# A change to a kernel

A Trainium2 kernel in raw Bass for eight cores. Each change is traced through the code before it is run; then its result is given, and at the end why.

## The inputs

From the reference program:

~~~python
kernel_name = 'mk_metaformer_d1_conv_nchw512_42a2f5'
~~~

The reference program's inputs, by name, type and shape, before any split over the cores:

~~~text
x: float32 [16, 512, 32, 32]
L0_conv_w_qkv: float32 [1536, 512]
L0_conv_w_proj: float32 [512, 512]
L0_conv_b_proj: float32 [512]
L0_ffn_fc1_w: float32 [2048, 512]
L0_ffn_fc1_b: float32 [2048]
L0_ffn_fc2_w: float32 [256, 2048]
L0_ffn_fc2_b: float32 [256]
~~~

## The kernel

This version passes the check below. Parts that the changes do not touch are left out, as marked.

~~~python
from contextlib import ExitStack
import concourse.bass as bass
from concourse import mybir
F32 = mybir.dt.float32
F32R = mybir.dt.float32r
F16 = mybir.dt.float16
I32 = mybir.dt.int32
ALU = mybir.AluOpType
ACT = mybir.ActivationFunctionType
AX = mybir.AxisListType
P = 128
CORES = 8
B_ALL = 16
B = B_ALL // CORES
C = 512
C_BITS = 9
J = C // P
N = 1024
H = N // 2
HD = 64
HEADS = C // HD
PAIRS = HEADS // 2
CHUNKS = N // P
HID = 2048
G = HID // P
M2 = C // 2
MT = M2 // P
T2 = N // 2
TAPS = 4
ROWS = J + 2
FIRST = 4
FT = N // FIRST
QUARTERS = 4
QH = HID // QUARTERS
UNITS = QUARTERS * MT
DEPTH = 3
SCRATCH = 1024
WARM_UP, WARM_MEAN, WARM_SPREAD = 11, 6, 10
DIRECT = 2
LN_C_EPS = 1e-6
LN_T_EPS = 1e-5
X_SCALE = 1024.0
E_SCALE = 32768.0
V_SCALE = 2.0 ** -19
LAG = 3
RING = 4
Q_PART, V_PART, K_PART = range(3)
COLUMN = {K_PART: C, Q_PART: 0, V_PART: 2 * C}
TAP_STEP = {1: 1, 3: 2, 4: 3}
K_SLOT = (CHUNKS, CHUNKS + 1, CHUNKS + 2, CHUNKS + 5)
M_SLOT = CHUNKS + 3
O_SLOT = CHUNKS + 6
MLP_SUM, MLP_MEAN, MLP_CENTRE, MLP_SQUARE, MLP_KEEP = 2, 5, (5, 6), (6, 7), 7
MLP_SQ_SUM, MLP_SQ_SPLIT, MLP_VAR, MLP_GUESS, MLP_BAND, MLP_LOW = 7, 8, 10, 9, (10, 11), 12
MLP_GAIN, MLP_GAIN_ROWS = (13, 15), (13, 14, 15, 16)
MLP_W1_HIGH, MLP_W2_HIGH, MLP_W2_LOW = (3, 5), 1, 1
class Count:
    def __init__(self, sem, per):
        self.sem, self.per = sem, per
    def at(self, b, n):
        return b * self.per + n
def wait(eng, count, b, n):
    if b >= 0:
        eng.wait_ge(count.sem, count.at(b, n))
def half(h):
    return slice(h * H, h * H + H)
def first_part(q):
    return slice(q * FT, q * FT + FT)
def rows(k):
    return slice(2 * k, 2 * k + 2)
def split3(nc, out, a_hi, a_lo, b_hi, b_lo, start, stop, skip=False):
    nc.tensor.matmul(out, a_hi, b_hi, start=start, stop=False, skip_group_check=skip)
    nc.tensor.matmul(out, a_hi, b_lo, start=False, stop=False, skip_group_check=skip)
    return nc.tensor.matmul(out, a_lo, b_hi, start=False, stop=stop, skip_group_check=skip)
class NormSems:
    def __init__(self, nc, ctx, tag):
        def sem(name):
            return ctx.enter_context(nc.semaphore(f"{name}_{tag}"))
# ... lines 79 to 93 left out
def program(nc, x_in, ident_dram, wqkv_dram, wproj_dram, bproj_dram, fc1_dram, fc1b_dram, coef_dram, fc2_dram, fc2b_dram, out):
# ... lines 95 to 98 left out
    def tensors(ctx):
        def sb(name, shape, dt=F32):
            return ctx.enter_context(nc.sbuf_tensor(name, shape, dt))
        return sb
    with base:
# ... lines 104 to 136 left out
            staged = sb("staged", [P, 2 * J * C])
# ... lines 138 to 141 left out
        with attn:
# ... lines 143 to 148 left out
            wq_hi = sb("wq_hi", [P, J, 3 * C], F16)
            wq_lo = sb("wq_lo", [P, J, 3 * C], F16)
            xn_hi = sb("xn_hi", [P, J, N], F16)
            xn_lo = sb("xn_lo", [P, J, N], F16)
# ... lines 153 to 177 left out
        def by_rows(ap):
            return ap.rearrange("p (j n) -> p j n", j=J)
        stage = {
            K_PART: by_rows(staged[:, 0:J * C]),
            Q_PART: by_rows(staged[:, J * C:2 * J * C]),
            V_PART: staged_v[:, :, :],
        }
        squares0 = [by_rows(early[:, q, :]) for q in range(FIRST)]
# ... lines 186 to 200 left out
        ring = [base.enter_context(nc.psum_tensor(f"ring{i}", [P, 2, H], F32)) for i in range(3)]
        qv_bank = base.enter_context(nc.psum_tensor("qv_bank", [P, PAIRS, P], F32))
        nbank = base.enter_context(nc.psum_tensor("norm_bank", [P, H], F32))
# ... lines 204 to 206 left out
        obank = [[ring[2][:, m, :] for m in range(MT)], [nbank[:, :], qv_flat]]
        spread_max = {Q_PART: ring[2][:, 0, 0:P], V_PART: ring[2][:, 1, FT:FT + P], K_PART: qv_flat[:, FT:FT + P]}
        mean0 = [nbank[:, 0:FT], qv_flat[:, 0:FT], nbank[:, 0:FT], ring[2][:, 1, 0:FT]]
        var0 = [nbank[:, 0:FT], qv_flat[:, 0:FT], nbank[:, 0:FT], nbank[:, 0:FT]]
        guess_row = (r0[:, :], r_sq[:, :])
        guess_rows = [guess_row, (run[:, half(0)], run[:, half(1)])]
        def first_guess_row(q):
            return r0[:, first_part(q % 2)], r_sq[:, first_part(q % 2)]
        def chunk_banks(t):
            return ring[t % 3][:, 0, :], ring[t % 3][:, 1, :]
        def k_bank(j):
            return ring[K_SLOT[j] % 3]
        def m_bank(p):
            return ring[(M_SLOT + p // 2) % 3][:, p % 2, :]
        def o_bank(j):
            return ring[(O_SLOT + j) % 3]
        def flat(bank):
            return bank[:, :, :].rearrange("p a n -> p (a n)")
        def sem(name):
            return base.enter_context(nc.semaphore(name))
        def cnt(name, per):
            return Count(sem(name), per)
# ... lines 229 to 241 left out
        w_bits = sem("w_bits")
        w_scaled = sem("w_scaled")
        w_hi_r = [sem(f"w_hi_ready{part}") for part in range(3)]
        w_lo_r = [sem(f"w_lo_ready{part}") for part in range(3)]
        tap0, tap = sem("first_taps"), sem("taps_added")
        w1_hi_r, w1_lo_r = sem("w1_hi_ready"), sem("w1_lo_ready")
# ... lines 248 to 298 left out
        z_r = [sem(f"z_ready{b}") for b in range(B)]
        def scale(part, column):
            return small[:, part, column:column + 1]
        def un_scale(part):
            return scale(part, 3)
        block = base.enter_context(nc.Block())
        @block.sync
        def _(sp):
            def load_weights(part, k=None):
                col, js = slice(COLUMN[part], COLUMN[part] + C), slice(0, J) if k is None else rows(k)
                sp.dma_start(stage[part][:, js, :], wqkv_dram[:, js, col]).then_inc(wq2_in if k else w_in[part], 16)
            def load_first(q):
                sp.dma_start(xb[:, 0, :, first_part(q)], x_dram[0][:, :, first_part(q)]).then_inc(x0_in[q], 16)
            load_first(0)
            for k in range(2):
                load_weights(Q_PART, k)
            sp.dma_start(ident[:, :], ident_dram).then_inc(ident_in, 16)
            load_weights(V_PART)
            for q in range(1, FIRST):
                load_first(q)
            load_weights(K_PART)
            sp.dma_start(xb[:, 1, :, :], x_dram[1]).then_inc(x1_in, 16)
            for to, source in ((wp[:, :, :], wproj_dram), (bproj[:, :], bproj_dram), (fc1b[:, :], fc1b_dram),
                               (fc2b[:, :], fc2b_dram), (coef[:, :, :], coef_dram)):
                sp.dma_start(to, source).then_inc(small_in, 16)
            for u in range(UNITS):
                n, m = divmod(u, MT)
# ... lines 326 to 337 left out
        def _(pool):
# ... lines 339 to 343 left out
            def pair_rows(x, added):
                add(pair_sum[:, :, :], x[:, 0:2], x[:, 2:4], ALU.add).then_inc(added, 1)
            def split_sum(norm, h, added, summed):
                if norm is t0:
                    pool.wait_ge(added, 3 * h + 1)
                    add(total[:, :], pair_sum[:, 0, :], pair_sum[:, 1, :], ALU.add).then_inc(added, 1)
                    pool.wait_ge(added, 3 * h + 3)
                else:
                    pool.wait_ge(added, 2 * h + 1)
                    add(total[:, :], pair_sum[:, 0, :], pair_sum[:, 1, :], ALU.add)
                    add(sum_hi[:, h, :], pair_sum[:, 0, :], pair_sum[:, 1, :], ALU.add).then_inc(added, 1)
                    pool.wait_ge(added, 2 * h + 2)
                add(sum_lo[:, h, :], total[:, :], sum_hi[:, h, :].bitcast(F32), ALU.subtract).then_inc(summed, 1)
            def channel_pair(norm, x, h):
                pair_rows(x[:, :, half(h)], norm.added)
            def channel_sum(norm, h):
                if norm is t0:
                    pool.wait_ge(n1.var, h + 1)
                split_sum(norm, h, norm.added, norm.summed)
            def square_pair(norm, sq, h):
                pool.wait_ge(norm.squared, 2 * h + 2)
                pair_rows(sq[h], norm.sq_added)
            def square_sum(norm, h):
                pool.wait_ge(norm.mean, h + 1)
                split_sum(norm, h, norm.sq_added, norm.sq_summed)
            def k_low(b, j):
                wait(pool, ek_hi_r, b, j + 1)
                add(ek_lo[:, j, :], e_tmp[:, j % 2, :], ek_hi[:, j, :].bitcast(F32),
                    ALU.subtract).then_inc(ek_lo_r.sem, 1)
            def w1_low(q):
                s = slice(q * QH, q * QH + QH)
                pool.wait_ge(w1_hi_r, q + 1)
                add(w1_lo[:, :, s], w1[:, :, s], w1_hi[:, :, s].bitcast(F32), ALU.subtract).then_inc(w1_lo_r, 1)
            def v_low(b, t):
                wait(pool, vn_hi_r, b, t + 1)
                add(vn_lo[:, t % DEPTH, :], vn[:, t % 2, :], vn_hi[:, t % DEPTH, :],
                    ALU.subtract).then_inc(vn_lo_r.sem, 1)
            def first_sum(q):
                pool.wait_ge(x0_in[q], 16)
                pool.wait_ge(xlo0, 2)
                add(pair0[:, q], xb[:, 0, 0:2, first_part(q)], xb[:, 0, 2:4, first_part(q)],
                    ALU.add).then_inc(added0[q], 1)
                pool.wait_ge(added0[q], 1)
                add(total0[:, 0, q, :], pair0[:, q, 0, :], pair0[:, q, 1, :], ALU.add).then_inc(added0[q], 1)
            def first_square_sum(q):
                pool.wait_ge(n0.squared, q + 1)
                add(pair0[:, q], squares0[q][:, 0:2, :], squares0[q][:, 2:4, :], ALU.add).then_inc(n0.sq_added, 1)
                pool.wait_ge(n0.sq_added, 2 * (q - DIRECT) + 1)
                add(total0[:, 1, q, :], pair0[:, q, 0, :], pair0[:, q, 1, :], ALU.add).then_inc(n0.sq_added, 1)
            def first_low(q):
                for k in range(2):
                    pool.wait_ge(xhi0, 2 * q + k + 1)
                    add(xn_lo[:, rows(k), first_part(q)], xc[:, rows(k), first_part(q)],
                        xn_hi[:, rows(k), first_part(q)], ALU.subtract).then_inc(xlo0, 1)
            def channel_pairs(b, h):
                norm = (t0, t1)[b]
                pool.wait_ge(norm.centred, 2 * h + 2)
                if b == 0:
                    pool.wait_ge(xlo1, 2)
                else:
                    pool.wait_ge(t1.sq_summed, 2)
                add(pairs[b][:, :, half(h)], xb[:, b, 0:4:2, half(h)], xb[:, b, 1:4:2, half(h)],
                    ALU.add).then_inc(paired.sem, 1)
            def keep(b, m):
                wait(pool, kept_band, b, m + 1)
                wait(pool, quaded, b, 2)
                pool.wait_ge((t0, t1)[b].meaned, 2)
                add(pairs[b][:, m, :].rearrange("p (t s) -> p t s", s=2),
                    quad[b][:, m, :].unsqueeze(2).broadcast_to((P, T2, 2)),
                    mean_row[b].rearrange("p (t s) -> p t s", s=2), ALU.add).then_inc(kept.sem, 1)
            def z_add(b, j):
                if b == 0:
                    pool.wait_ge(merged, j // 2 + 1)
                else:
                    wait(pool, kept, b, j // 2 + 1)
                wait(pool, x_gained, b, 3 + j // 2)
                add(xb[:, b, j, :], xb[:, b, j, :], pairs[b][:, j // 2, :], ALU.add).then_inc((z_r[0], z_base)[b], 1)
            for q in range(DIRECT, FIRST):
                first_sum(q)
            first_low(1)
            for q in range(DIRECT, FIRST):
                first_square_sum(q)
            for t in range(CHUNKS):
                if t:
                    v_low(0, t - 1)
                if t == 2:
                    first_low(2)
                if t in (3, 5):
                    pool.wait_ge(x1_in, 16)
                    channel_pair(n1, xb[:, 1, :, :], t // 2 - 1)
                    channel_sum(n1, t // 2 - 1)
                if t == 4:
                    first_low(3)
            square_pair(n1, sq_c1, 0)
            square_sum(n1, 0)
            v_low(0, CHUNKS - 1)
            square_pair(n1, sq_c1, 1)
            square_sum(n1, 1)
            for j in range(3):
                k_low(0, j)
            wait(pool, x1_r, 0, J)
            channel_pair(t0, xb[:, 0, :, :], 0)
            channel_sum(t0, 0)
            for t in range(1, CHUNKS):
                v_low(1, t - 1)
                if t == 1:
                    channel_pair(t0, xb[:, 0, :, :], 1)
                if t == 2:
                    channel_sum(t0, 1)
                if t in (3, 5):
                    square_pair(t0, sq_t0, t // 2 - 1)
                if t in (4, 6):
# ... lines 456 to 487 left out
        def _(act):
            nc.scalar.preload_act_table_set("natural_log_exp_and_others")
            act.wait_ge(consts, 4)
            def copy(to, source, **more):
                return nc.scalar.activation(to, source, ACT.Copy, **more)
            def query_bound():
                act.wait_ge(wq2_in, 16)
                nc.scalar.activation(unread[:, rows(0), :], stage[Q_PART][:, rows(1), :], ACT.Abs,
                                     accum_out=scale(Q_PART, 5)).then_inc(w_half_max, 1)
            def weight_bound(part):
                act.wait_ge(w_in[part], 16)
                nc.scalar.activation(unread, stage[part], ACT.Abs,
                                     accum_out=scale(part, 0)).then_inc(w_row_max[part], 1)
            def guess(norm, bank, h, eps, row, free=None):
                act.wait_ge(norm.var, h + 1)
                if free is not None:
                    act.wait_ge(*free)
                r, square = row
                nc.scalar.activation(r, bank, ACT.Ln, bias=eps[:, 0:1]).then_inc(norm.logged, 1)
                act.wait_ge(norm.logged, h + 1)
                nc.scalar.activation(r, r, ACT.Exp, scale=-0.5).then_inc(norm.guessed, 1)
                act.wait_ge(norm.guessed, h + 1)
                nc.scalar.activation(square, r, ACT.Square).then_inc(norm.guess_sq, 1)
            def weight_high(part):
                act.wait_ge(w_scaled, 2 * part + 1)
                col = slice(COLUMN[part], COLUMN[part] + C)
                for k in range(2):
                    copy(wq_hi[:, rows(k), col], stage[part][:, rows(k), :],
                         scale=scale(part, 4)).then_inc(w_hi_r[part], 1)
            def first_square(q):
                act.wait_ge(n0.centred, q + 1)
                nc.scalar.activation(squares0[q], xc[:, :, first_part(q)], ACT.Square).then_inc(n0.squared, 1)
            def first_high(q):
                for k in range(2):
                    act.wait_ge(xs0, 2 * q + k + 1)
                    copy(xn_hi[:, rows(k), first_part(q)], xc[:, rows(k), first_part(q)]).then_inc(xhi0, 1)
            def first_guess(q):
                guess(n0, var0[q], q, eps_c, first_guess_row(q), (n0.inv_dev, q - 1) if q >= 2 else None)
            def square(norm, x, to, h):
                for k in range(2):
                    act.wait_ge(norm.centred, 2 * h + k + 1)
                    nc.scalar.activation(to[h][:, rows(k), :], x[:, rows(k), half(h)],
                                         ACT.Square).then_inc(norm.squared, 1)
            def keep_mean(norm, b, bank, h):
                act.wait_ge(norm.centred, 2 * h + 2)
                if b:
                    wait(act, o_full, 1, J)
                else:
                    act.wait_ge(xlo1, 2)
                copy(mean_row[b][:, half(h)], bank).then_inc(norm.meaned, 1)
            def k_tile(b, j):
                wait(act, k_biased, b, j + 1)
                if j == 0:
                    wait(act, ek_lo_r, b - 1, 3)
                    if b:
                        act.wait_ge(t0.sq_added, 1)
                elif j == 1:
                    wait(act, ek_last, b - 1, 1)
                else:
                    wait(act, ek_lo_r, b, j - 1)
                nc.scalar.activation(e_tmp[:, j % 2, :], flat(k_bank(j)), ACT.Exp, bias=k_bias[:, j:j + 1],
                                     scale=un_scale(K_PART), accum_out=k_sum[:, j:j + 1]).then_inc(k_exp.sem, 1)
            def k_high(b, j):
                wait(act, k_exp, b, j + 1)
                wait(act, o_full, b - 1, J)
                if j == PAIRS - 1:
                    wait(act, k_inved, b, 2)
                    copy(ek_hi[:, j, :], e_tmp[:, j % 2, :], scale=k_inv[:, j:j + 1]).then_inc(ek_hi_r.sem, 1)
                else:
                    copy(ek_hi[:, j, :], e_tmp[:, j % 2, :]).then_inc(ek_hi_r.sem, 1)
            def q_high(b, t):
                bank = chunk_banks(t)[0]
                wait(act, q_shift, b, t + 1)
                nc.scalar.activation(bank, bank, ACT.Exp, scale=un_scale(Q_PART)).then_inc(q_exp.sem, 1)
                wait(act, q_exp, b, t + 1)
                if t < DEPTH:
                    wait(act, qv_used, b - 1, CHUNKS)
                else:
                    wait(act, qv_used, b, t - DEPTH + 1)
                copy(eq_hi[:, t % DEPTH, :], bank, scale=E_SCALE).then_inc(eq_hi_r.sem, 1)
            def v_high(b, t):
                wait(act, v_norm, b, t + 1)
                copy(vn_hi[:, t % DEPTH, :], vn[:, t % 2, :]).then_inc(vn_hi_r.sem, 1)
            def block_diagonal(b):
                wait(act, qv_used, b, CHUNKS)
                wait(act, m_full, b - 1, PAIRS)
                for d in range(2):
                    s = slice(d * HD, d * HD + HD)
                    copy(qv[s, :, s], qv_bank[s, :, s]).then_inc(qv_r.sem, 1)
            def mt_high(b, p):
                wait(act, m_full, b, p + 1)
                if p == 0:
                    wait(act, k_gained, b, 1)
                    act.wait_ge(n1.sq_added, 3)
                by = un_scale(V_PART) if p == PAIRS - 1 else k_gain[:, p:p + 1]
                copy(mt_hi[:, p, :], m_bank(p), scale=by).then_inc(mt_hi_r.sem, 1)
            def first_tap(u):
                n, m = divmod(u, MT)
                act.wait_ge(fc1_in[u % 2], 16 * (u // 2) + 16)
                if u == 0:
                    act.wait_ge(small_in, 80)
                    act.wait_ge(n0.var, FIRST)
                copy(w1[:, m, n * QH:n * QH + QH], fc1_st[:, u % 2, 0, :], scale=coef[:, m, 0:1]).then_inc(tap0, 1)
            def sum_high(added, h):
                act.wait_ge(added, 3 * h + 2)
                copy(sum_hi[:, h, :], total[:, :]).then_inc(added, 1)
            def w1_high(q):
                act.wait_ge(tap, (q + 1) * MT * (TAPS - 1))
                copy(w1_hi[:, :, q * QH:q * QH + QH], w1[:, :, q * QH:q * QH + QH]).then_inc(w1_hi_r, 1)
            def w2_high(k):
                act.wait_ge(fc2_in, 16)
                s = slice(k * G // 2, k * G // 2 + G // 2)
                copy(w2_hi[:, s, :], w2[:, s, :]).then_inc(w2_hi_r, 1)
            def ll_high(b):
                wait(act, quaded, b, 2)
                if b == 0:
                    wait(act, m_full, 1, PAIRS)
                copy(ll_hi[b][:, :, :], quad[b], scale=-0.25).then_inc(ll_hi_r.sem, 1)
            def keep_band(b, m):
                act.wait_ge(half_b, 1)
                wait(act, ll_lo_r, b, 1)
                nc.scalar.activation(quad[b][:, m, :], quad[b][:, m, :], ACT.Identity, scale=0.125,
                                     bias=half_fc2b[:, m:m + 1]).then_inc(kept_band.sem, 1)
            def hidden(i):
                b, g = divmod(i, G)
                wait(act, h_full, b, g + 1)
                nc.scalar.activation(hbank[i % RING], hbank[i % RING], ACT.Gelu,
                                     bias=fc1b[:, g:g + 1]).then_inc(h_act.sem, 1)
                act.wait_ge(h_act.sem, i + 1)
                if i >= RING:
                    act.wait_ge(h_used.sem, i - RING + 1)
                copy(h_hi[:, i % RING, :], hbank[i % RING]).then_inc(h_hi_r.sem, 1)
            first_square(0)
            query_bound()
            first_guess(0)
            weight_high(Q_PART)
            first_high(0)
            weight_bound(V_PART)
            first_square(1)
            weight_high(V_PART)
            first_guess(1)
            q_high(0, 0)
            weight_bound(K_PART)
            first_high(1)
            for q in range(2, FIRST):
                first_square(q)
            for t in range(1, CHUNKS):
                if t == 3:
                    first_guess(3)
                q_high(0, t)
                v_high(0, t - 1)
                if t == 1:
                    first_guess(2)
                if t == 2:
                    first_high(2)
                if t == 3:
                    first_high(3)
                if t == 4:
                    weight_high(K_PART)
            square(n1, xc, sq_c1, 0)
            v_high(0, CHUNKS - 1)
            square(n1, xc, sq_c1, 1)
            for u in range(2):
                first_tap(u)
            k_tile(0, 0)
            k_high(0, 0)
            k_tile(0, 1)
            k_high(0, 1)
            block_diagonal(0)
            guess(n1, stat[0], 0, eps_c, guess_row, (n0.inv_dev, FIRST))
            k_tile(0, 2)
            k_high(0, 2)
            for p in range(PAIRS):
                mt_high(0, p)
            guess(n1, stat[1], 1, eps_c, guess_row, (n1.inv_dev, 1))
            k_tile(0, 3)
            k_high(0, 3)
            for h in range(2):
                act.wait_ge(xs1, h + 1)
                wait(act, k_full, 0, PAIRS)
                copy(xn_hi[:, :, half(h)], xc[:, :, half(h)]).then_inc(xhi1, 1)
            for u in range(2, 5):
                first_tap(u)
# ... lines 671 to 707 left out
            for i in range(2 * G):
# ... lines 709 to 715 left out
                if i == MLP_SUM:
                    act.wait_ge(t1.added, J - 1)
                    copy(sum1_hi[:, :], run).then_inc(t1.added, 1)
                if i in MLP_SQUARE:
                    h = MLP_SQUARE.index(i)
# ... lines 721 to 729 left out
                if i == MLP_SQ_SPLIT:
# ... lines 731 to 733 left out
                    for h in range(2):
                        copy(sum1_hi[:, half(h)], (total[:, :], total_b)[h]).then_inc(t1.sq_added, 1)
                if i == MLP_GUESS:
                    nc.scalar.preload_act_table_set("natural_log_exp_and_others")
# ... lines 738 to 744 left out
        def _(dve):
            stt, tt = nc.vector.scalar_tensor_tensor, nc.vector.tensor_tensor
            def query_max():
                dve.wait_ge(w_in[Q_PART], 16)
                nc.vector.tensor_reduce(scale(Q_PART, 0), stage[Q_PART][:, rows(0), :], AX.XY, ALU.max,
                                        apply_absolute_value=True).then_inc(w_half_max, 1)
                dve.wait_ge(w_half_max, 2)
                tt(scale(Q_PART, 0), scale(Q_PART, 0), scale(Q_PART, 5), ALU.max).then_inc(w_row_max[Q_PART], 1)
            def weight_diagonal(part):
                dve.wait_ge(ident_in, 16)
                if part:
                    dve.wait_ge(w_spread, part)
                dve.wait_ge(w_row_max[part], 1)
                nc.vector.tensor_scalar(diag[:, :], ident[:, :], scale(part, 0), 1e-30, ALU.mult, ALU.add).then_inc(w_diag, 1)
            def weight_scale(part):
                n = 2 * part
                dve.wait_ge(w_spread, part + 1)
                nc.vector.reduce_max(scale(part, 1), spread_max[part], AX.X).then_inc(w_bits, 1)
                dve.wait_ge(w_bits, n + 1)
                nc.vector.tensor_scalar(scale(part, 2).bitcast(I32), scale(part, 1).bitcast(I32), 0x7F800000, None,
                                        ALU.bitwise_and).then_inc(w_bits, 1)
                dve.wait_ge(w_bits, n + 2)
                nc.vector.tensor_scalar(scale(part, 4).bitcast(I32), scale(part, 2).bitcast(I32), -1.0,
                                        float((268 - C_BITS) * 2 ** 23), ALU.mult, ALU.add).then_inc(w_scaled, 1)
                undo = (-20 if part == V_PART else -24) + C_BITS
                nc.vector.tensor_scalar(un_scale(part).bitcast(I32), scale(part, 2).bitcast(I32), 1.0,
                                        float(undo * 2 ** 23), ALU.mult, ALU.add).then_inc(w_scaled, 1)
            def weight_low(part):
                col = slice(COLUMN[part], COLUMN[part] + C)
                for k in range(2):
                    dve.wait_ge(w_hi_r[part], k + 1)
                    dve.wait_ge(w_scaled, 2 * part + 1)
                    stt(wq_lo[:, rows(k), col], stage[part][:, rows(k), :], scale(part, 4), wq_hi[:, rows(k), col],
                        ALU.mult, ALU.subtract).then_inc(w_lo_r[part], 1)
            def first_centre(q):
                dve.wait_ge(n0.mean, q + 1)
                tt(xc[:, :, first_part(q)], xb[:, 0, :, first_part(q)],
                   mean0[q].unsqueeze(1).broadcast_to((P, J, FT)), ALU.subtract).then_inc(n0.centred, 1)
            def newton(norm, bank, h, eps, row):
                r, square = row
                dve.wait_ge(norm.guess_sq, h + 1)
                stt(bank, bank, eps, square, ALU.add, ALU.mult).then_inc(norm.guess_err, 1)
                dve.wait_ge(norm.guess_err, h + 1)
                stt(bank, bank, 3.0, r, ALU.subtract, ALU.mult).then_inc(norm.inv_dev, 1)
            def first_scale(q):
                newton(n0, var0[q], q, LN_C_EPS, first_guess_row(q))
                dve.wait_ge(n0.inv_dev, q + 1)
                for k in range(2):
                    dve.wait_ge(n0.squared, q + 1)
                    stt(xc[:, rows(k), first_part(q)], xc[:, rows(k), first_part(q)], -0.5 * X_SCALE,
                        var0[q].unsqueeze(1).broadcast_to((P, 2, FT)), ALU.mult, ALU.mult).then_inc(xs0, 1)
            def centre(norm, x, to, bank, h):
                for k in range(2):
                    dve.wait_ge(norm.mean, h + 1)
                    tt(to[:, rows(k), half(h)], x[:, rows(k), half(h)], bank.unsqueeze(1).broadcast_to((P, 2, H)),
                       ALU.subtract).then_inc(norm.centred, 1)
            def x_scale(h):
                dve.wait_ge(n1.inv_dev, h + 1)
                dve.wait_ge(n1.squared, 2 * h + 2)
                stt(xc[:, :, half(h)], xc[:, :, half(h)], -0.5 * X_SCALE,
                    stat[h].unsqueeze(1).broadcast_to((P, J, H)), ALU.mult, ALU.mult).then_inc(xs1, 1)
            def first_low():
                for k in range(2):
                    dve.wait_ge(xhi0, k + 1)
                    tt(xn_lo[:, rows(k), first_part(0)], xc[:, rows(k), first_part(0)],
                       xn_hi[:, rows(k), first_part(0)], ALU.subtract).then_inc(xlo0, 1)
            def x_low(h):
                dve.wait_ge(xhi1, h + 1)
                tt(xn_lo[:, :, half(h)], xc[:, :, half(h)], xn_hi[:, :, half(h)], ALU.subtract).then_inc(xlo1, 1)
            def k_tile(b, j):
                wait(dve, k_full, b, j + 1)
                nc.vector.reduce_max(k_max[:, j:j + 1], flat(k_bank(j)), AX.X).then_inc(k_maxed.sem, 1)
                wait(dve, k_maxed, b, j + 1)
                nc.vector.tensor_scalar(k_bias[:, j:j + 1], k_max[:, j:j + 1], un_scale(K_PART), -1.0, ALU.mult,
                                        ALU.mult).then_inc(k_biased.sem, 1)
            def heads(ap):
                return ap.rearrange("p (h d) -> p h d", h=HEADS)
            def spread(ap):
                return ap.unsqueeze(2).broadcast_to((P, HEADS, HD))
            def q_shift_chunk(b, t):
                bank = heads(chunk_banks(t)[0])
                wait(dve, q_full, b, t + 1)
                nc.vector.reduce_max(q_max[:, t % 2, :], bank, AX.X).then_inc(q_maxed.sem, 1)
                wait(dve, q_maxed, b, t + 1)
                tt(bank, bank, spread(q_max[:, t % 2, :]), ALU.subtract).then_inc(q_shift.sem, 1)
            def v_chunk(b, t):
                q_bank, v_bank = chunk_banks(t)
# ... lines 832 to 843 left out
            def q_low(b, t):
                wait(dve, eq_hi_r, b, t + 1)
                stt(eq_lo[:, t % DEPTH, :], chunk_banks(t)[0], E_SCALE, eq_hi[:, t % DEPTH, :], ALU.mult,
                    ALU.subtract).then_inc(eq_lo_r.sem, 1)
            def add_tap(u, i):
                n, m = divmod(u, MT)
                to = w1[:, m, n * QH:n * QH + QH]
                if i == 1:
                    dve.wait_ge(fc1_in[u % 2], 16 * (u // 2) + 16)
                    dve.wait_ge(tap0, u + 1)
                else:
                    dve.wait_ge(tap, u * (TAPS - 1) + i - 1)
                stt(to, fc1_st[:, u % 2, i, :], coef[:, m, i:i + 1], to, ALU.mult, ALU.add).then_inc(tap, 1)
            def gather(u):
                for i in range(1, TAPS):
                    add_tap(u, i)
            def w2_low(k):
                g = slice(k * G // 2, k * G // 2 + G // 2)
                dve.wait_ge(w2_hi_r, k + 1)
                tt(w2_lo[:, g, :], w2[:, g, :], w2_hi[:, g, :].bitcast(F32), ALU.subtract).then_inc(w2_lo_r, 1)
            def k_gains(b):
                js = slice(0, PAIRS - 1)
                wait(dve, k_exp, b, PAIRS - 1)
                nc.vector.reciprocal(k_inv[:, js], k_sum[:, js]).then_inc(k_inved.sem, 1)
                wait(dve, k_inved, b, 1)
                nc.vector.tensor_scalar(k_gain[:, js], k_inv[:, js], un_scale(V_PART), None,
                                        ALU.mult).then_inc(k_gained.sem, 1)
            def mt_low(b, p):
                wait(dve, mt_hi_r, b, p + 1)
                by = un_scale(V_PART) if p == PAIRS - 1 else k_gain[:, p:p + 1]
                stt(mt_lo[:, p, :], m_bank(p), by, mt_hi[:, p, :].bitcast(F32), ALU.mult,
                    ALU.subtract).then_inc(mt_lo_r.sem, 1)
            def last_k_low(b):
                j = PAIRS - 1
                wait(dve, k_exp, b, PAIRS)
                nc.vector.reciprocal(k_inv[:, j:j + 1], k_sum[:, j:j + 1]).then_inc(k_inved.sem, 1)
                gather(5 if b else 1)
                wait(dve, ek_hi_r, b, PAIRS)
                stt(ek_lo[:, j, :], e_tmp[:, j % 2, :], k_inv[:, j:j + 1], ek_hi[:, j, :].bitcast(F32), ALU.mult,
                    ALU.subtract).then_inc(ek_last.sem, 1)
            def residual(b, j):
                wait(dve, o_full, b, j + 1)
                stt(xb[:, b, j, :], flat(o_bank(j)), bproj[:, j:j + 1], xb[:, b, j, :], ALU.add,
                    ALU.add).then_inc(x1_r.sem, 1)
            def low_band(norm, b, h):
                t, t2 = half(h), slice(h * H // 2, h * H // 2 + H // 2)
                dve.wait_ge(norm.inv_dev, h + 1)
                wait(dve, paired, b, h + 1)
                p = pairs[b]
                tt(p[:, :, t], p[:, :, t], stat[h].unsqueeze(1).broadcast_to((P, MT, H)),
                   ALU.mult).then_inc(pair_normed.sem, 1)
                wait(dve, pair_normed, b, h + 1)
                tt(quad[b][:, :, t2], p[:, :, h * H:h * H + H:2], p[:, :, h * H + 1:h * H + H:2],
                   ALU.add).then_inc(quaded.sem, 1)
            def ll_low(b):
                wait(dve, ll_hi_r, b, 1)
                wait(dve, quaded, b, 2)
                stt(ll_lo[b][:, :, :], quad[b], -0.25, ll_hi[b][:, :, :].bitcast(F32), ALU.mult,
                    ALU.subtract).then_inc(ll_lo_r.sem, 1)
            def gain_row(b, h):
                wait(dve, pair_normed, b, h + 1)
                nc.vector.tensor_scalar(stat[h], stat[h], -0.5, 1.0, ALU.mult, ALU.add).then_inc(gained.sem, 1)
            def gain_rows(b, h, k):
                wait(dve, gained, b, h + 1)
                wait(dve, paired, b, h + 1)
                tt(xb[:, b, rows(k), half(h)], xb[:, b, rows(k), half(h)],
                   stat[h].unsqueeze(1).broadcast_to((P, 2, H)), ALU.mult).then_inc(x_gained.sem, 1)
            def gains(b, h):
                gain_row(b, h)
                for k in range(2):
                    gain_rows(b, h, k)
            def hidden_low(i):
                dve.wait_ge(h_hi_r.sem, i + 1)
                if i >= RING:
                    dve.wait_ge(h_used.sem, i - RING + 1)
                tt(h_lo[:, i % RING, :], hbank[i % RING], h_hi[:, i % RING, :].bitcast(F32),
                   ALU.subtract).then_inc(h_lo_r.sem, 1)
            def merge(m):
                wait(dve, h_used, 0, G)
                wait(dve, kept, 0, m + 1)
                row = pairs[0][:, m, :].rearrange("p (t s) -> p t s", s=2)
                stt(row, obank[0][m].unsqueeze(2).broadcast_to((P, T2, 2)), 0.5, row, ALU.mult,
                    ALU.add).then_inc(merged, 1)
            def result(j):
                m = j // 2
                dve.wait_ge(o_done, m + 1)
                dve.wait_ge(z_base, j + 1)
                row = xb[:, 1, j, :].rearrange("p (t s) -> p t s", s=2)
                stt(row, obank[1][m].unsqueeze(2).broadcast_to((P, T2, 2)), 0.5, row, ALU.mult,
                    ALU.add).then_inc(z_r[1], 1)
            first_centre(0)
            query_max()
            weight_diagonal(Q_PART)
            weight_scale(Q_PART)
            first_scale(0)
            weight_low(Q_PART)
            first_low()
            weight_diagonal(V_PART)
            first_centre(1)
            weight_scale(V_PART)
            q_shift_chunk(0, 0)
            weight_low(V_PART)
            first_scale(1)
            q_shift_chunk(0, 1)
            first_centre(2)
            first_centre(3)
            weight_diagonal(K_PART)
            v_chunk(0, 0)
            q_low(0, 0)
            weight_scale(K_PART)
            for t in range(2, CHUNKS):
                q_shift_chunk(0, t)
                if t == 2:
                    first_scale(2)
                v_chunk(0, t - 1)
                q_low(0, t - 1)
                if t == 3:
                    first_scale(3)
                if t == 5:
                    weight_low(K_PART)
                if t in (6, 7):
                    dve.wait_ge(xlo0, 2 * FIRST)
                    centre(n1, xb[:, 1, :, :], xc, nbank[:, :], t - 6)
            v_chunk(0, CHUNKS - 1)
            q_low(0, CHUNKS - 1)
            for j in range(2):
                k_tile(0, j)
            gather(0)
            k_tile(0, 2)
            newton(n1, stat[0], 0, LN_C_EPS, guess_row)
            k_gains(0)
            x_scale(0)
            for p in range(PAIRS):
                mt_low(0, p)
            k_tile(0, 3)
            newton(n1, stat[1], 1, LN_C_EPS, guess_row)
            last_k_low(0)
            x_scale(1)
# ... lines 982 to 1023 left out
            for i in range(2 * G):
# ... lines 1025 to 1029 left out
                if i == MLP_SUM:
                    dve.wait_ge(t1.added, J)
                    tt(sum1_lo[:, :], run, sum1_hi[:, :].bitcast(F32), ALU.subtract).then_inc(t1.summed, 1)
                if i in MLP_CENTRE:
                    h = MLP_CENTRE.index(i)
# ... lines 1035 to 1040 left out
                if i == MLP_SQ_SPLIT:
                    for h in range(2):
                        dve.wait_ge(t1.sq_added, 3 + h)
                        tt(sum1_lo[:, half(h)], (total[:, :], total_b)[h],
                           sum1_hi[:, half(h)].bitcast(F32), ALU.subtract).then_inc(t1.sq_summed, 1)
                if i == MLP_GUESS:
                    for h in range(2):
# ... lines 1048 to 1061 left out
        def _(pe):
            pe.wait_ge(consts, 4)
            def spread_sum(bank, hi, lo):
                nc.tensor.matmul(bank, ones[:, :], hi, start=True, stop=False)
                return nc.tensor.matmul(bank, ones[:, :], lo, start=False, stop=True)
            def mean(norm, h):
                pe.wait_ge(norm.summed, h + 1)
                if h:
                    pe.wait_ge(norm.centred, 2)
                    if norm is t0:
                        pe.wait_ge(t0.meaned, 1)
                elif norm is t0:
                    pe.wait_ge(xs1, 1)
                else:
                    pe.wait_ge(xs0, 2 * FIRST)
                spread_sum(nbank[:, :], sum_hi[:, h, :], sum_lo[:, h, :]).then_inc(norm.mean, 1)
            def variance(norm, h):
                pe.wait_ge(norm.sq_summed, h + 1)
                if h:
                    wait(pe, qv_r, 1 if norm is t0 else 0, 2)
                else:
                    pe.wait_ge(norm.centred, 4)
                    if norm is t0:
                        pe.wait_ge(t0.meaned, 2)
                spread_sum(stat[h], sum_hi[:, h, :], sum_lo[:, h, :]).then_inc(norm.var, 1)
            def k_tile(b, j):
                if j < PAIRS - 1:
                    wait(pe, v_norm, b, 6 + j)
                    wait(pe, eq_lo_r, b, 6 + j)
                else:
                    wait(pe, k_exp, b, 3)
                if b == 0 and j == 0:
                    pe.wait_ge(w_hi_r[K_PART], 2)
                    pe.wait_ge(w_lo_r[K_PART], 2)
                w = slice(C + j * P, C + j * P + P)
                for h in range(2):
                    for c in range(J):
                        last = split3(nc, k_bank(j)[:, h, :], wq_hi[:, c, w], wq_lo[:, c, w],
                                      xn_hi[:, c, half(h)], xn_lo[:, c, half(h)], c == 0, c == J - 1)
                last.then_inc(k_full.sem, 1)
            def projection(t, part):
                ts = slice(t * P, t * P + P)
                w = slice(COLUMN[part], COLUMN[part] + C)
                for c in range(J):
                    last = split3(nc, chunk_banks(t)[part], xn_hi[:, c, ts], xn_lo[:, c, ts],
                                  wq_hi[:, c, w], wq_lo[:, c, w], c == 0, c == J - 1)
                return last
            def chunk(b, t):
                if t >= DEPTH:
                    wait(pe, v_norm, b, t - DEPTH + 1)
                    wait(pe, eq_lo_r, b, t - DEPTH + 1)
# ... lines 1113 to 1119 left out
                if b and t % 4 == 0:
                    pe.wait_ge(xlo1, t // 4 + 1)
                projection(t, Q_PART).then_inc(q_full.sem, 1)
                if b == 0 and t == 2:
                    weight_spread(K_PART)
                    first_variance(2)
                if b == 0 and t == 3:
                    first_variance(3)
                projection(t, V_PART).then_inc(v_full.sem, 1)
            HI_HI, HI_LO, LO_HI = range(3)
            def first_query(t, kind):
                a, w = (xn_hi, xn_hi, xn_lo)[kind], (wq_hi, wq_lo, wq_hi)[kind]
                for c in range(J):
                    if t == 0 and kind == HI_HI:
                        pe.wait_ge(w_hi_r[Q_PART], c // 2 + 1)
                        pe.wait_ge(xhi0, c // 2 + 1)
                    if t == 0 and kind == HI_LO:
                        pe.wait_ge(w_lo_r[Q_PART], c // 2 + 1)
                    if t == 0 and kind == LO_HI:
                        pe.wait_ge(xlo0, c // 2 + 1)
                    last = nc.tensor.matmul(chunk_banks(t)[0], a[:, c, t * P:t * P + P], w[:, c, 0:C],
                                            start=kind == HI_HI and c == 0, stop=kind == LO_HI and c == J - 1)
                return last
            def first_value(t):
                if t == 0:
                    pe.wait_ge(w_hi_r[V_PART], 2)
                    pe.wait_ge(w_lo_r[V_PART], 2)
                projection(t, V_PART).then_inc(v_full.sem, 1)
            def qv_chunk(b, t):
                wait(pe, eq_lo_r, b, t + 1)
                wait(pe, vn_lo_r, b, t + 1)
                if t == 0:
                    if b:
                        wait(pe, qv_r, b - 1, 2)
                        pe.wait_ge(xs1, 2)
                    else:
                        pe.wait_ge(xs0, 4)
                        pe.wait_ge(w_bits, 5)
                i = t % DEPTH
                for p in range(PAIRS):
                    s = slice(p * P, p * P + P)
                    last = split3(nc, qv_bank[:, p, :], eq_hi[:, i, s], eq_lo[:, i, s], vn_hi[:, i, s],
                                  vn_lo[:, i, s], t == 0 and p == 0, t == CHUNKS - 1, True)
                last.then_inc(qv_used.sem, 1)
            def all_channels(bank, x):
                for j in range(J):
                    last = nc.tensor.matmul(bank, ones32, x(j), start=j == 0, stop=j == J - 1)
                return last
            def first_mean(q):
                if q < DIRECT:
                    pe.wait_ge(x0_in[q], 16)
                    all_channels(mean0[q], lambda j: xb[:, 0, j, first_part(q)]).then_inc(n0.mean, 1)
                else:
                    pe.wait_ge(added0[q], 2)
                    if q == 2:
                        pe.wait_ge(xs0, 2)
                    else:
                        pe.wait_ge(w_bits, 3)
                    nc.tensor.matmul(mean0[q], ones32, total0[:, 0, q, :], start=True, stop=True).then_inc(n0.mean, 1)
            def first_variance(q):
                if q < DIRECT:
                    pe.wait_ge(n0.squared, q + 1)
                    all_channels(var0[q], lambda j: squares0[q][:, j, :]).then_inc(n0.var, 1)
                else:
                    pe.wait_ge(n0.sq_added, 2 * (q - DIRECT) + 2)
                    if q == FIRST - 1:
                        pe.wait_ge(xs0, 2 * q)
                    else:
                        pe.wait_ge(n0.centred, q + 1)
                    nc.tensor.matmul(var0[q], ones32, total0[:, 1, q, :], start=True, stop=True).then_inc(n0.var, 1)
            def weight_spread(part):
                pe.wait_ge(w_diag, part + 1)
                if part == K_PART:
                    pe.wait_ge(xs0, 4)
                nc.tensor.matmul(spread_max[part], ones32, diag[:, :], start=True, stop=True).then_inc(w_spread, 1)
            def keep_warm(n):
                for _ in range(n):
                    nc.tensor.matmul(ring[1][:, 1, 0:P], ones32, ones32, start=True, stop=True)
# ... lines 1198 to 1200 left out
            first_variance(0)
            weight_spread(Q_PART)
            keep_warm(WARM_SPREAD)
            first_mean(1)
# ... lines 1205 to 1207 left out
            first_query(0, LO_HI).then_inc(q_full.sem, 1)
            weight_spread(V_PART)
            first_query(1, HI_LO)
            first_query(1, LO_HI).then_inc(q_full.sem, 1)
# ... lines 1212 to 1216 left out
            for b in range(B):
# ... lines 1218 to 1244 left out
                def o_part(j, p):
                    js = slice(j * P, j * P + P)
                    for h in range(2):
                        last = split3(nc, o_bank(j)[:, h, :], mt_hi[:, p, js], mt_lo[:, p, js],
                                      ek_hi[:, p, half(h)], ek_lo[:, p, half(h)], p == 0, p == PAIRS - 1)
                    return last
# ... lines 1251 to 1269 left out
            def fc1(i):
# ... lines 1271 to 1277 left out
                if b == 0 and g % (G // QUARTERS) == 0:
                    pe.wait_ge(w1_lo_r, g // (G // QUARTERS) + 1)
                gs = slice(g * P, g * P + P)
                for m in range(MT):
                    last = split3(nc, hbank[i % RING], w1_hi[:, m, gs], w1_lo[:, m, gs], ll_hi[b][:, m, :],
                                  ll_lo[b][:, m, :], m == 0, m == MT - 1)
                last.then_inc(h_full.sem, 1)
            def fc2(i, m):
# ... lines 1286 to 1292 left out
                if b == 0 and g % (G // 2) == 0:
                    pe.wait_ge(w2_lo_r, g // (G // 2) + 1)
                ms = slice(m * P, m * P + P)
                last = split3(nc, obank[b][m], w2_hi[:, g, ms], w2_lo[:, g, ms], h_hi[:, i % RING, :],
                              h_lo[:, i % RING, :], g == 0, g == G - 1)
# ... lines 1298 to 1319 left out
def kernel(**inputs):
# ... lines 1321 to 1331 left out
    def tiles(w):
        return np.ascontiguousarray(w.reshape(-1, P, w.shape[1]).transpose(1, 0, 2))
    def by_tile(w, j):
        return np.ascontiguousarray(w.reshape(w.shape[0], P, j).transpose(0, 2, 1).reshape(w.shape[0], -1))
# ... lines 1336 to 1350 left out
    x_in = nc.dram_tensor("in_x", (B, C, N), F32, kind="ExternalInput").ap()
    aps = [nc.dram_tensor(f"in_{k}", v.shape, F32, kind="ExternalInput").ap() for k, v in weights.items()]
    out = nc.dram_tensor("out_0_dram", (B, C, N), F32, kind="ExternalOutput").ap()
# ... lines 1354 to 1358 left out
~~~

## The check

Each version is built for the chip and then run in the instruction-level simulator with its race detector on. The run must end, and the outputs must be finite and agree with the reference within bounds. A version can fail by a data race, a semaphore race, a deadlock, NaN or inf, wrong values, a read of memory that it has not written, or a refusal by the build. The simulator fills memory that was never written with NaN and refuses most reads of bytes that still belong to an earlier tile. The race detector takes semaphore waits and drains, with what follows from them, as order. Queue order serves between TensorE's matmuls and transposes, except in the row-tile case below; on another engine it does not order a compute instruction's write after an earlier compute instruction's read, whatever the distance. It also counts as data races, when nothing orders them, two engines on one PSUM bank and 32-partition quadrant, reads included; two matmuls from different row tiles of one tiling mode into one bank and quadrant; and two Pool instructions in which different Q7 cores both read or both write the same 16 partitions, the cores being counted from each operand's start partition. A wait on an engine's compute instruction covers its earlier compute instructions. Most reads of SBUF or PSUM bytes last written under another tensor's name are refused, padding included.

## Change 1, to the kernel above

~~~diff
--- before.py
+++ after.py
@@ -395,6 +395,12 @@
                     pool.wait_ge(xhi0, 2 * q + k + 1)
                     add(xn_lo[:, rows(k), first_part(q)], xc[:, rows(k), first_part(q)],
                         xn_hi[:, rows(k), first_part(q)], ALU.subtract).then_inc(xlo0, 1)
+            def weight_low(part):
+                col = slice(COLUMN[part], COLUMN[part] + C)
+                for k in range(2):
+                    pool.wait_ge(w_hi_r[part], 2 * k + 2)
+                    add(wq_lo[:, rows(k), col], stage[part][:, rows(k), :], wq_hi[:, rows(k), col],
+                        ALU.subtract).then_inc(w_lo_r[part], 1)
             def channel_pairs(b, h):
                 norm = (t0, t1)[b]
                 pool.wait_ge(norm.centred, 2 * h + 2)
@@ -420,6 +426,7 @@
                 add(xb[:, b, j, :], xb[:, b, j, :], pairs[b][:, j // 2, :], ALU.add).then_inc((z_r[0], z_base)[b], 1)
             for q in range(DIRECT, FIRST):
                 first_sum(q)
+            weight_low(V_PART)
             first_low(1)
             for q in range(DIRECT, FIRST):
                 first_square_sum(q)
@@ -434,6 +441,8 @@
                     channel_sum(n1, t // 2 - 1)
                 if t == 4:
                     first_low(3)
+                if t == 5:
+                    weight_low(K_PART)
             square_pair(n1, sq_c1, 0)
             square_sum(n1, 0)
             v_low(0, CHUNKS - 1)
@@ -508,12 +517,17 @@
                 nc.scalar.activation(r, r, ACT.Exp, scale=-0.5).then_inc(norm.guessed, 1)
                 act.wait_ge(norm.guessed, h + 1)
                 nc.scalar.activation(square, r, ACT.Square).then_inc(norm.guess_sq, 1)
-            def weight_high(part):
+            def weight_high(part, ks=(0, 1)):
                 act.wait_ge(w_scaled, 2 * part + 1)
                 col = slice(COLUMN[part], COLUMN[part] + C)
-                for k in range(2):
-                    copy(wq_hi[:, rows(k), col], stage[part][:, rows(k), :],
-                         scale=scale(part, 4)).then_inc(w_hi_r[part], 1)
+                for k in ks:
+                    source = stage[part][:, rows(k), :]
+                    if part == Q_PART:
+                        copy(wq_hi[:, rows(k), col], source, scale=scale(part, 4)).then_inc(w_hi_r[part], 1)
+                    else:
+                        copy(source, source, scale=scale(part, 4)).then_inc(w_hi_r[part], 1)
+                        act.wait_ge(w_hi_r[part], 2 * k + 1)
+                        copy(wq_hi[:, rows(k), col], source).then_inc(w_hi_r[part], 1)
             def first_square(q):
                 act.wait_ge(n0.centred, q + 1)
                 nc.scalar.activation(squares0[q], xc[:, :, first_part(q)], ACT.Square).then_inc(n0.squared, 1)
@@ -624,8 +638,9 @@
             first_high(0)
             weight_bound(V_PART)
             first_square(1)
-            weight_high(V_PART)
+            weight_high(V_PART, (0,))
             first_guess(1)
+            weight_high(V_PART, (1,))
             q_high(0, 0)
             weight_bound(K_PART)
             first_high(1)
@@ -644,6 +659,7 @@
                     first_high(3)
                 if t == 4:
                     weight_high(K_PART)
+            act.wait_ge(w_lo_r[K_PART], 2)
             square(n1, xc, sq_c1, 0)
             v_high(0, CHUNKS - 1)
             square(n1, xc, sq_c1, 1)
@@ -773,7 +789,7 @@
                 col = slice(COLUMN[part], COLUMN[part] + C)
                 for k in range(2):
                     dve.wait_ge(w_hi_r[part], k + 1)
-                    dve.wait_ge(w_scaled, 2 * part + 1)
+                    dve.wait_ge(w_scaled, 1)
                     stt(wq_lo[:, rows(k), col], stage[part][:, rows(k), :], scale(part, 4), wq_hi[:, rows(k), col],
                         ALU.mult, ALU.subtract).then_inc(w_lo_r[part], 1)
             def first_centre(q):
@@ -942,7 +958,6 @@
             first_centre(1)
             weight_scale(V_PART)
             q_shift_chunk(0, 0)
-            weight_low(V_PART)
             first_scale(1)
             q_shift_chunk(0, 1)
             first_centre(2)
@@ -959,8 +974,6 @@
                 q_low(0, t - 1)
                 if t == 3:
                     first_scale(3)
-                if t == 5:
-                    weight_low(K_PART)
                 if t in (6, 7):
                     dve.wait_ge(xlo0, 2 * FIRST)
                     centre(n1, xb[:, 1, :, :], xc, nbank[:, :], t - 6)
@@ -1091,7 +1104,7 @@
                 else:
                     wait(pe, k_exp, b, 3)
                 if b == 0 and j == 0:
-                    pe.wait_ge(w_hi_r[K_PART], 2)
+                    pe.wait_ge(w_hi_r[K_PART], 4)
                     pe.wait_ge(w_lo_r[K_PART], 2)
                 w = slice(C + j * P, C + j * P + P)
                 for h in range(2):
@@ -1142,7 +1155,7 @@
                 return last
             def first_value(t):
                 if t == 0:
-                    pe.wait_ge(w_hi_r[V_PART], 2)
+                    pe.wait_ge(w_hi_r[V_PART], 4)
                     pe.wait_ge(w_lo_r[V_PART], 2)
                 projection(t, V_PART).then_inc(v_full.sem, 1)
             def qv_chunk(b, t):
~~~

### Trace

1. The diff, hunk by hunk.
 - Pool gains `weight_low(part)`: it reads `stage[part]` (fp32) and `wq_hi` (fp16), writes `wq_lo`, waits on `w_hi_r[part]`, increments `w_lo_r[part]`.
 - Pool calls it for V after `first_sum(3)` and for K at the end of trip t=5.
 - ACT `weight_high` takes `ks`. For V and K it scales `stage` in place, waits, then copies to `wq_hi`, making four increments.
 - ACT splits `weight_high(V_PART)` around `first_guess(1)`.
 - ACT waits `w_lo_r[K_PART] >= 2` before `square(n1, xc, sq_c1, 0)`.
 - DVE `weight_low` waits `w_scaled >= 1`; its V and K calls go.
 - PE waits for 4 instead of 2 on `w_hi_r` of K and V.

2. Counts on `w_hi_r`. For V, k=0: the scaling copy gives 1, `act.wait_ge(w_hi_r[part], 2 * k + 1)` asks 1, the fp16 copy gives 2. For k=1: 3, wait 3, then 4. Pool asks `2 * k + 2`, so 2 and then 4, each the fp16 copy of that half. ACT cannot reach 2 without having finished the first scaling copy. K counts alike. Q keeps its single copies and ends at 2, matching PE's `c // 2 + 1`. No value can be met by a wrong increment.

3. Are the numbers the same? `scale(part, 4)` is made from exponent bits masked by 0x7F800000, so it is a power of two and the fp32 product in `stage` is exact in the ordinary range. `wq_hi` is its fp16 rounding, and Pool's subtract gives the remainder that DVE's multiply-subtract gave. Values hold.

4. Does the in-place scaling race with the earlier read by `weight_bound`? On ACT, queue order does not order that write after a read. The chain is `weight_bound(V)` to `w_row_max[V]`, DVE `weight_diagonal` to `w_diag`, PE `weight_spread` to `w_spread`, DVE `weight_scale` to `w_scaled`, then `act.wait_ge(w_scaled, 2 * part + 1)`. With V=1 that asks 3, with K=2 it asks 5; each `weight_scale` adds 2, the first of them behind `scale(part, 4)`. This also puts the DMA load before the write. The semaphore chain closes it.

5. Is the Pool operand legal? Both sources and the output are SBUF, the dtypes are fp32 and fp16 into fp16, and the two-row slice has the same form as in `first_low`. All operands start at the tensor's first partition, so each Q7 core keeps its own 16 partitions. The Trainium skill's GPSIMD page warns that consecutive Pool instructions are no barrier between cores; here nothing crosses cores, and both sources come from ACT behind a semaphore. Legal.

6. `wq_lo` readers. V: `first_value(0)` waits `w_hi_r[V] >= 4` and `w_lo_r[V] >= 2`, the two Pool increments. K: `k_tile(0, 0)` waits 4 and 2. Both are PE, whose later reads follow in queue order. No column is read before its write.

7. Who overwrites `stage[K]` while Pool still reads it? Formerly DVE's K subtract preceded `centre(n1, ...)`, so ACT's wait on `n1.centred` covered it. `sq_c1` is defined in omitted lines and may lie in `staged`; the new `act.wait_ge(w_lo_r[K_PART], 2)` stands ahead of both squares. Pool's second increment lies behind `w_hi_r[K] >= 4`, which also settles ACT's own reads and writes there. Closed by that wait.

8. `stage[V]`: is a later writer unordered with the Pool read? DVE's `v_chunk(0, 0)` follows `v_full`, which follows PE's wait on `w_lo_r[V]`; the K-phase tensors come later still. Printed writers are covered. Some SP loads are omitted and cannot be judged.

9. DVE without its two calls. After the V call came `first_scale(1)`, which waits on `guess_sq` and `squared` for itself; `q_shift_chunk(0, 1)` waits on `q_full`. After the K call come `centre` trips t=6, 7, guarded by `xlo0 >= 2 * FIRST` (8) and `n1.mean`. The remaining Q call asks `w_scaled >= 1`, equal to the old `2 * 0 + 1`. Nothing printed leaned on the lost waits.

10. Deadlock around K. ACT issues `weight_high(K)` at t=4, then `q_high`/`v_high` for t=5 to 7, then waits for Pool. Pool at t=5 first does `v_low(0, 4)`, needing `vn_hi_r >= 5` from ACT's t=5 trip, then the `n1` channel sum, which needs `x1_in` and its own counts, then the K subtract. ACT's `q_high(0, 7)` asks `qv_used >= 5`, and chunk 4 needs `vn_lo_r >= 5`, already issued on Pool ahead of the K subtract. The ACT wait therefore ends.

11. Deadlock around V. Pool reaches the V subtract after `first_sum(2)` and `(3)`, which need `x0_in` and `xlo0 >= 2` from DVE; `added0` is thus posted first. ACT between the halves runs `first_guess(1)`, needing `n0.var >= 2`, that is PE `first_variance(1)`, whose own waits are `n0.squared >= 2`, posted by ACT earlier. A new cycle would need PE to issue `first_value(0)` ahead of `first_variance(1)`: the first now waits for `w_hi_r[V]` = 4, which lies behind `first_guess(1)`. PE lines 1212 to 1216, which would show this order, are left out. The printed waits let the variance go early: its squares come from ACT before any V scaling, so issuing it first costs PE nothing. The point stays open, with no printed line showing a cycle.

12. Later Pool work. `first_low(1)` needs `xhi0 >= 3` and 4 from ACT after `q_high(0, 0)`, which waits on `q_shift`, itself on `q_full`, posted before any V projection. `first_square_sum(2)` needs `n0.squared >= 3`; the means feeding it need only the already posted `added0`. Both run on.

13. Weighing. Counts, values, the in-place write, the `staged` reuse and the moved reads all close on printed waits. The riskiest new access is the in-place write and Pool read of `stage[K]` before `sq_c1`, closed by `act.wait_ge(w_lo_r[K_PART], 2)`. The remaining doubt is a hang through the unprinted PE order of step 11. The forecast is a pass.

Verdict before the run: it passes the check (chance of passing: 80 in 100).

### Result

The version passed the check. It also gave the right result on a Trainium2 chip.

## Why change 1 passed

A near version failed with a data race:

~~~text
RaceCondition: Single-core race (core 0)
WRITE(staged) without proper synchronization with prior op READ(staged) which is Pool instruction #39, but this WRITE is only synchronized with Pool instructions through #34.
Prior Instruction I-165 :  PL TensorTensor wait:S[w_hi_ready2]>=2 out=[dt.float16@wq_lo_set+512:[[6144, 128], [1536, 2], [1, 512]]] in=[dt.float32@staged_set:[[4096, 128], [1, 1024]], dt.float16@wq_hi_set+512:[[6144, 128], [1536, 2], [1, 512]]] op=AluOpType.subtract  update:S[w_lo_ready2]++1
[cut]
~~~

From that version to this one:

~~~diff
--- before.py
+++ after.py
@@ -660,4 +660,5 @@
                 if t == 4:
                     weight_high(K_PART)
+            act.wait_ge(w_lo_r[K_PART], 2)
             square(n1, xc, sq_c1, 0)
             v_high(0, CHUNKS - 1)
~~~

The change moves the K subtract from DVE to Pool, and that move removes an ordering. In the passing kernel, DVE issued `weight_low(K_PART)` at t=5, ahead of `centre` at t=6 and t=7. ACT's `act.wait_ge(norm.centred, ...)` in `square` therefore also covered the DVE reads of `staged`. A Pool subtract is not covered by that wait.

The near version lacks only `act.wait_ge(w_lo_r[K_PART], 2)`. Its message names an unordered WRITE of `staged` against a Pool read that waits `w_hi_ready2` >= 2, with `wq_hi` at +512 (`COLUMN[K_PART]` = `C`) and 1024 columns of `staged` from offset 0. That read is the k=0 pass of Pool's `weight_low(K_PART)`. The message as printed, which is cut, does not name the writer. It is likely ACT's `square(n1, xc, sq_c1, 0)`, since the added wait stands directly before it and cures the race; the definition of `sq_c1` is not printed.

Pool posts the second `w_lo_r[K_PART]` only after its k=1 pass, so the count of 2 orders both reads before the squares. The rule comes from the check and the message: an order between two engines needs semaphore waits or drains, with what follows from them, that cover the reading instruction. The version passed the simulator and, separately, gave the right result on the chip.

The trace in hindsight. Step 7 decided it: it saw that the old cover through `n1.centred` was lost and that the new wait replaces it.

Step 12 is false in "need only the already posted `added0`": `first_mean(2)` also waits `xs0` >= 2 and `first_mean(3)` also waits `w_bits` >= 3.

Step 8 rests on left-out lines for `v_chunk`, step 11 on the left-out PE order, and step 12 partly on it too; step 7 guessed that `sq_c1` lies in `staged`, which the near message makes likely. The clean run settles the open hang of step 11 for this version, and step 8's doubt about SP loads as far as the detector sees.

To carry over. When a reader of a shared staging buffer moves to another engine, find which wait of the buffer's next writer used to cover that read through the old engine's order, and check that a semaphore of the new engine replaces it.
